# A change to a kernel

A Trainium2 kernel in raw Bass. Each change is traced through the code before it is run; then its result is given, and at the end why.

## The inputs

The reference program's inputs, by name, type and shape:

~~~text
x: float32 [8, 64, 512]
ctx_4096: float32 [8, 1601, 512]
L0_xattn_Wq_d: float32 [512, 64]
L0_xattn_W_qk: float32 [64, 512]
L0_xattn_Wkv_d: float32 [512, 32]
L0_xattn_Wv_u: float32 [32, 512]
L0_attn_freqs_cos: float32 [1, 64]
L0_attn_freqs_sin: float32 [1, 64]
L0_attn_wq: float32 [4096, 512]
L0_attn_wk: float32 [1024, 512]
L0_attn_wv: float32 [1024, 512]
L0_attn_wo: float32 [512, 4096]
L0_attn_k_cache: float32 [128, 32, 8, 128]
L0_attn_v_cache: float32 [128, 32, 8, 128]
L0_attn_block_idx: int32 [16]
L0_ffn_w1: float32 [1792, 512]
L0_ffn_mean_w1: float32 [1792, 512]
L0_ffn_w2: float32 [512, 1792]
L0_ffn_mean_w2: float32 [512, 1792]
L0_ffn_w3: float32 [1792, 512]
L0_ffn_mean_w3: float32 [1792, 512]
~~~

## The kernel

This version passes the check below. Parts that the changes do not touch are left out, as marked.

~~~python
from contextlib import ExitStack
import concourse.bass as bass
from concourse import mybir
F32 = mybir.dt.float32
F32R = mybir.dt.float32r
I32 = mybir.dt.int32
ALU = mybir.AluOpType
ACT = mybir.ActivationFunctionType
AX = mybir.AxisListType
P = 128
BANK = 512
BATCH, SEQ, DIM = 8, 64, 512
TOK = BATCH * SEQ
TT = TOK // P
DC = DIM // P
EPS = 1e-5
XH, LQ, LKV, XHD = 16, 64, 32, 32
NCTX = 1601
FULL = NCTX // P
TAIL = NCTX - FULL * P
KT = FULL + 1
XQ = XH * SEQ
QTILES = XQ // P
GROUPS = P // LKV
PER_GROUP = FULL // GROUPS
MAIN = PER_GROUP * P
SHIFT = 3 * LKV
STACK = SHIFT + 1
OW = XHD + 1
# ... lines 30 to 32 left out
BLOCK, NBLK, TOPK = 32, 128, 16
NSEL = TOPK * BLOCK
ST = NSEL // P
KEYS = NSEL + SEQ
HALF = KEYS // 2
# ... lines 38 to 40 left out
SLOTS = 3
# ... lines 42 to 44 left out
def wait(eng, sem, count):
    if isinstance(count, int) and count <= 0:
        return
    eng.wait_ge(sem, count)
def stand_alone(eng, core):
    eng.wait_ge(core.first_stage, 1)
class Core:
    def __init__(self, nc, ctx, arg, out):
        self.nc, self.ctx, self.arg, self.out = nc, ctx, arg, out
        self.address = {}
        self.psum = ctx.enter_context(nc.psum_tensor("psum", [P, 8, BANK], F32))
# ... lines 56 to 67 left out
    def over(self, name, shape, dt, old, skip=0):
        return self.nc.alloc_sbuf_tensor_at(name, shape, dt, offset=self.address[old] + skip)
    def sem(self, name, ctx=None):
        return (ctx or self.ctx).enter_context(self.nc.semaphore(name))
class LayerNorm:
    def __init__(self, core, name, ctx, parts=None, exact=None, exact_tokens=0, first_bank=0, normed=None, banks=None):
        self.core, self.parts, self.exact, self.exact_tokens, self.first_bank = core, parts, exact, exact_tokens, first_bank
# ... lines 75 to 91 left out
    def bank(self, j):
# ... lines 93 to 115 left out
    def rest_variance(self, dve):
        for j in range(1, TT):
            dve.bn_stats(self.stats[:, j, :], self.core.x[:, j, :]).then_inc(self.s_stats, 1)
        for j in range(1, TT):
            dve.wait_ge(self.s_stats, j + 1)
            dve.bn_aggr(self.mean_var[:, j, :], self.stats[:, j, :]).then_inc(self.s_agg, 1)
        dve.wait_ge(self.s_agg, TT)
        dve.tensor_scalar(self.rstd[:, 1:TT], self.mean_var[:, 1:TT, 1], EPS, None, ALU.add).then_inc(self.s_var, 1)
    def rest_root(self, act):
        act.wait_ge(self.s_var, 2)
        act.activation(self.rstd[:, 1:TT], self.rstd[:, 1:TT], ACT.Sqrt).then_inc(self.s_root, 1)
    def rest_normalise(self, dve):
        dve.wait_ge(self.s_root, 2)
        dve.reciprocal(self.rstd[:, 1:TT], self.rstd[:, 1:TT]).then_inc(self.s_rstd, 1)
        dve.wait_ge(self.s_rstd, 2)
        for j in range(1, TT):
            dve.tensor_scalar(self.normed[:, j, :], self.core.x[:, j, :], self.mean_var[:, j, 0:1],
                              self.rstd[:, j:j + 1], ALU.subtract, ALU.mult).then_inc(self.s_norm, 1)
# ... lines 134 to 152 left out
    def tile_turn(self, pe, j):
        pe.wait_ge(self.s_norm, j + 1)
        for c in range(DC):
            mm = pe.transpose(self.core.psum[:, self.bank(j), c * P:(c + 1) * P],
# ... lines 157 to 164 left out
    def tile_low(self, dve, j):
        dve.wait_ge(self.s_high, j + 1)
        cols = slice(j * P, (j + 1) * P)
# ... lines 168 to 172 left out
    def turn(self, pe):
        for j in range(TT):
            pe.wait_ge(self.s_norm, j + 1)
            for c in range(DC):
                mm = pe.transpose(self.core.psum[:, self.first_bank + j, c * P:(c + 1) * P],
# ... lines 178 to 188 left out
    def low_parts(self, dve):
        for j in range(TT):
            dve.wait_ge(self.s_tr, j + 1)
            dve.wait_ge(self.s_high, j + 1)
            cols = slice(j * P, (j + 1) * P)
# ... lines 194 to 196 left out
    ctx = core.arg["ctx"]
# ... lines 198 to 200 left out
    ctx = core.arg["ctx"]
    for c in range(DC):
        sp.dma_start(ctx_t[0][:, c, :], ctx[0:1, :, c, :].rearrange("a p n -> (a p) n")).then_inc(done[c], 16)
def gather_cache(core, sp, index):
    keys_by_feature = core.cache[:, 0].rearrange("p t c -> p (t c)")
    width = NKV * BLOCK
    for n in range(TOPK):
        blk = sp.value_load(index[0:1, n:n + 1], min_val=0, max_val=NBLK - 1)
        sp.dma_start(keys_by_feature[:, n * width:(n + 1) * width],
                     core.arg["k_cache"][bass.ds(blk, 1)].rearrange("a d c -> (a d) c")).then_inc(core.cache_in, 16)
        rows = slice((n * BLOCK) % P, (n * BLOCK) % P + BLOCK)
# ... lines 212 to 214 left out
def load_kv_weights(core, kv, sp, g):
    for k, name in enumerate(("wk", "wv")):
        sp.dma_start(kv["by_feature"][:, g, k, :], core.arg[name][g]).then_inc(kv["in"][g], 16)
# ... lines 218 to 223 left out
def load_ffn_weights(core, raw, done, sp, c):
    for k, pair in enumerate((("w1", "mean_w1"), ("w3", "mean_w3"), ("w2", "mean_w2"))):
        for i, name in enumerate(pair):
            sp.dma_start(raw[:, k, i, :], core.arg[name][c * P:(c + 1) * P, :]).then_inc(done, 16)
PIECES = 4
PIECE_KEYS = 402
PIECE_AT = (0, 400, 800, NCTX - PIECE_KEYS)
PAIRS = PIECES // 2
MAXIMA = PAIRS * QTILES
UNITS = (KT + 1) // 2
ADDS = KT // 2
HALVES = 2 * KT
SCORE_BANKS = 3
U_BANK = 3
C_COPIES = 3 * (GROUPS + 1)
C_WIDTH = MAIN + TAIL
# ... lines 240 to 251 stand in the diff
    return (4, 6)[i % 2]
def rows_of(t):
    return P if t < FULL else TAIL
def tiles_of(u):
    return range(2 * u, min(2 * u + 2, KT))
def cross_attention(core, w, own):
    nc, arg, psum = core.nc, core.arg, core.psum
    ctx_t = w["ctx_t"]
    index = core.sb("index", [1, TOPK], I32, ctx=own)
    c_parts = core.sb("c_parts", [P, C_WIDTH], ctx=own)
    c_high = core.sb("c_high", [P, C_WIDTH], F32R, ctx=own)
    c_low = core.sb("c_low", [P, C_WIDTH], F32R, ctx=own)
    max_part = core.sb("max_part", [P, QTILES, PAIRS], ctx=own)
    probs = [core.sb(f"probs{i}", [P, XQ], ctx=own) for i in range(4)]
    sums = [core.sb(f"prob_sums{i}", [P, XQ], ctx=own) for i in range(ADDS)]
    u_all = core.sb("u_all", [P, 2, BANK], ctx=own)
    rden = core.sb("rden", [P, XH // 2], ctx=own)
    mixed = core.sb("mixed", [P, XH, XHD], ctx=own)
    w_raw = core.sb("w_raw", [P, 3, 2, PIECE], ctx=own)
# ... lines 271 to 286 stand in the diff
    s_wv = core.sem("value_weight_in", own)
    s_rot = core.sem("angles_in", own)
    s_zero = core.sem("zeroed", own)
    s_rest = core.sem("rest_zeroed", own)
# ... lines 291 to 293 left out
    s_cqsb = core.sem("cq_copied", own)
    s_q = core.sem("q_done", own)
    s_qhi = core.sem("q_high_done", own)
    s_qraw = core.sem("q_copied", own)
    s_qlo = [core.sem(f"q_low_done{i}", own) for i in range(2)]
    s_ctx = core.ctx_in
    s_idx = core.sem("index_in", own)
    s_raw = [core.sem(f"w_raw_in{i}", own) for i in range(3)]
    s_diff = core.sem("w_diff_done", own)
    s_abs = core.sem("w_abs_done", own)
    s_c = core.sem("compressed", own)
    s_cp = core.sem("c_parts_copied", own)
# ... lines 306 to 311 stand in the diff
    s_max = core.sem("max_part_done", own)
    s_neg = core.sem("max_negated", own)
    s_mt = core.sem("max_turned", own)
    s_shift = core.sem("shift_row_done", own)
# ... lines 316 to 327 left out
    flat = {n: arg[n].rearrange("r c -> (r c)").rearrange("(p f) -> p f", p=P) for pair in wnames for n in pair}
    def prob_buffer(b, t):
        return probs[(KT * b + t) % 4]
    def units_done(b, t):
        g = KT * b + t - 4
        return (g // KT) * UNITS + (g % KT) // 2 + 1 if g >= 0 else 0
    def pairs_summed(b, t):
# ... lines 335 to 346 stand in the diff
                          part[g * LKV:(g + 1) * LKV, 0:MAIN].bitcast(F32)).then_inc(s_ct, 16)
        eng.dma_start(c_t[row:row + LKV, b % 3, FULL * P:NCTX].bitcast(F32),
                      part[0:LKV, MAIN:C_WIDTH].bitcast(F32)).then_inc(s_ct, 16)
    with nc.Block() as block:
        @block.sync
        def _(sp):
            def load_pieces(k, i):
                wait(sp, s_abs, 3 * (k - 1) + i + 1)
                for j, n in enumerate(wnames[i]):
                    sp.dma_start(w_raw[:, i, j, :], flat[n][:, k * PIECE:(k + 1) * PIECE]).then_inc(s_raw[i], 16)
            def place_keys(b):
# ... lines 358 to 381 stand in the diff
                             arg["Wv_u"].rearrange("l (h d) -> l h d", h=XH)).then_inc(s_wv, 16)
            sp.dma_start(index[:, :], arg["block_idx"].rearrange("(a k) -> a k", a=1)).then_inc(s_idx, 16)
            sp.wait_ge(s_c, 1)
            load_context(core, ctx_t, sp, 2, 0)
            for i in range(3):
                load_pieces(0, i)
            place_keys(1)
            sp.wait_ge(s_c, 2)
            load_context(core, ctx_t, sp, 3, 1)
            for b in range(2, BATCH):
# ... lines 392 to 394 left out
                place_keys(b)
                if b + 2 < BATCH:
                    sp.wait_ge(s_c, b + 1)
                    load_context(core, ctx_t, sp, b + 2, b % 2)
# ... lines 399 to 403 left out
            for i in range(3):
                load_pieces(BATCH - 1, i)
        @block.gpsimd
        def _(pool):
            def difference(k, i):
                pool.wait_ge(s_raw[i], 32 * (k + 1))
                pool.tensor_tensor(w_raw[:, i, 0, :], w_raw[:, i, 0, :], w_raw[:, i, 1, :],
                                   ALU.subtract).then_inc(s_diff, 1)
            def add_pair(b, u):
                pool.wait_ge(s_exp, HALVES * b + 4 * u + 4)
                wait(pool, s_den, b)
                pool.tensor_tensor(sums[u][:, :], prob_buffer(b, 2 * u)[:, :], prob_buffer(b, 2 * u + 1)[:, :],
                                   ALU.add).then_inc(s_add, 1)
            def add_tail(b):
                pool.wait_ge(s_exp, HALVES * (b + 1))
                pool.wait_ge(s_add, (ADDS + 1) * b + ADDS)
                pool.tensor_tensor(sums[ADDS - 1][0:TAIL, :], sums[ADDS - 1][0:TAIL, :],
# ... lines 421 to 427 stand in the diff
            pool.wait_ge(s_zero, 1)
            pool.affine_select(out=core.ident[:, :], in_=core.ident[:, :], compare_op=ALU.not_equal, fill=1.0,
                               base=0, pattern=[[-1, P]], channel_multiplier=1).then_inc(s_mask, 1)
            pair = swap[:, :].rearrange("p (i e) -> p i e", e=2)
# ... lines 432 to 438 left out
            pool.memset(ones[:, :], 1.0).then_inc(s_rest, 1)
            pool.wait_ge(s_mask, 3)
            pool.wait_ge(s_rest, 1)
# ... lines 442 to 444 left out
            for n, base in enumerate((2 * LKV, 3 * LKV)):
                pool.wait_ge(s_mask, 3 + n)
                pool.memset(wv_u[base:base + 1, :, XHD:XHD + 1], 1.0).then_inc(s_mask, 1)
            pool.wait_ge(s_mask, 5)
            pool.memset(max_row[:, :, :], 0.0).then_inc(s_rest, 1)
            pool.wait_ge(s_rest, 2)
            pool.memset(c_t[0:SHIFT, :, NCTX:KT * P].bitcast(F32), 0.0).then_inc(s_rest, 1)
# ... lines 452 to 461 stand in the diff
                    pool.tensor_tensor(query_rows(j, odd, 2 * LKV, SHIFT), query_copy(j, odd),
                                       query_rows(j, odd, 0, LKV), ALU.subtract).then_inc(s_qlo[1], 1)
            pool.wait_ge(s_q, TT)
            pool.wait_ge(s_qlo[1], 2 * (TT - 1))
            for s in range(BATCH):
                for u in range(ADDS):
# ... lines 468 to 470 left out
                    if s == 0 and u == 0:
                        compressed_low(2)
                add_tail(s)
                if s + 3 < BATCH:
# ... lines 475 to 504 stand in the diff
                             core.ident[0:LKV, 0:LKV]).then_inc(s_nat, 1)
# ... lines 506 to 519 stand in the diff
                    pe.wait_ge(s_d, 2 * (b - 1))
                elif i == 3 and b == 1:
                    pe.wait_ge(s_cnat, 3)
                elif i == 3 and b > 1:
                    pe.wait_ge(s_mix, b - 1)
                else:
                    pe.wait_ge(s_max, MAXIMA * b + (2 if i == 2 else i - 1))
                for k in range(2):
                    at = PIECE_AT[2 * pair + k]
                    mm = pe.matmul(psum[:, bank + k, 0:PIECE_KEYS],
                                   q_t[0:SHIFT, b, 2 * qt:2 * qt + 2, :].rearrange("p h n -> p (h n)"),
                                   c_t[0:SHIFT, b % 3, at:at + PIECE_KEYS], start=True, stop=True)
                mm.then_inc(s_sa, 1)
            def turn_max(b):
                pe.wait_ge(s_neg, b + 1)
                for qt in range(QTILES):
                    mm = pe.transpose(psum[0:STACK, TURN_BANK + qt // 4, (qt % 4) * P:(qt % 4 + 1) * P], max_row[:, qt, :],
                                      core.ident[:, :])
                mm.then_inc(s_mt, 1)
            def scores(b, t):
                lhs = c_t[0:STACK, b % 3, t * P:t * P + rows_of(t)]
                rhs = q_t[0:STACK, b, :, :].rearrange("p h n -> p (h n)")
                for half in range(2):
                    n = HALVES * b + 2 * t + half
                    wait(pe, s_exp, n - SCORE_BANKS + 1)
# ... lines 545 to 548 left out
            def values(b, u):
# ... lines 550 to 554 left out
                for half in range(2):
                    cols = slice(half * BANK, (half + 1) * BANK)
                    for odd, t in enumerate(tiles):
                        at = 2 * LKV * half + LKV * odd
                        mm = pe.matmul(psum[at:at + LKV, U_BANK, :], c_nat[0:rows_of(t), b % 3, t, :],
                                       prob_buffer(b, t)[0:rows_of(t), cols],
                                       start=(u == 0), stop=(t + 2 >= KT))
                mm.then_inc(s_pv, 1)
            def denominators(b):
                if b + 3 < BATCH:
                    pe.wait_ge(s_cnat, b + 4)
                elif b + 1 < BATCH:
                    pe.wait_ge(s_max, MAXIMA * (b + 2) - 1)
                else:
                    pe.wait_ge(s_d, 2 * b)
                for k in range(ADDS // 2):
                    pe.wait_ge(s_add, (ADDS + 1) * b + (2 * k + 2 if k < ADDS // 2 - 1 else ADDS + 1))
                    for half in range(2):
                        for odd in range(2):
                            at = 2 * LKV * half + LKV * odd
                            mm = pe.matmul(psum[at:at + LKV, DEN_BANK, :], ones[:, :],
                                           sums[2 * k + odd][:, half * BANK:(half + 1) * BANK],
                                           start=(k == 0), stop=(k == ADDS // 2 - 1))
                mm.then_inc(s_den, 1)
            def mix(b):
                if b + 2 < BATCH:
                    pe.wait_ge(s_max, MAXIMA * (b + 2) + 1)
                elif b + 1 < BATCH:
                    pe.wait_ge(s_shift, BATCH)
# ... lines 584 to 587 left out
                for j in range(XH // 2):
                    for half in range(2):
                        mm = pe.matmul(psum[half * SEQ:(half + 1) * SEQ, MIX_BANK, j * OW:(j + 1) * OW],
                                       u_all[:, half, j * SEQ:(j + 1) * SEQ], wv_u[:, half * (XH // 2) + j, :],
                                       start=True, stop=True)
                mm.then_inc(s_o, 1)
# ... lines 594 to 602 stand in the diff
                pe.wait_ge(s_cqsb, 1 if j == 0 else 2)
                if j == 1:
# ... lines 605 to 639 stand in the diff
            for b in range(BATCH):
                lead = b + 1 < BATCH
                if lead:
                    max_scores(b + 1, 0)
                for u in range(UNITS - 2):
# ... lines 645 to 647 left out
                    if b == 0 and u == 0:
                        compress(2)
# ... lines 650 to 674 left out
            mix(BATCH - 1)
        @block.scalar
        def _(act):
            def exponential(b, t):
                rows = rows_of(t)
                for half in range(2):
                    n = HALVES * b + 2 * t + half
                    act.wait_ge(s_sb, n + 1)
                    if half == 0:
                        wait(act, s_pv, units_done(b, t))
                        wait(act, s_add, pairs_summed(b, t))
                    act.activation(prob_buffer(b, t)[0:rows, half * BANK:(half + 1) * BANK],
                                   psum[0:rows, n % SCORE_BANKS, :], ACT.Exp, scale=XSCALE).then_inc(s_exp, 1)
# ... lines 688 to 698 stand in the diff
                act.activation(q_t[SHIFT:STACK, b, :, :].rearrange("p (a h) n -> p a (h n)", a=2),
                               psum[SHIFT:STACK, TURN_BANK:TURN_BANK + 2, :], ACT.Copy).then_inc(s_shift, 1)
            def abs_sum(k, i):
                act.wait_ge(s_diff, 3 * k + i + 1)
                act.activation(w_raw[:, i, 0, :], w_raw[:, i, 0, :], ACT.Abs,
                               accum_out=core.abs_sum[:, k:k + 1, i]).then_inc(s_abs, 1)
            def copy_den(b):
                act.wait_ge(s_den, b + 1)
                wait(act, s_o, b)
                for half in range(2):
                    act.activation(u_all[2 * LKV:P, half, :],
                                   psum[half * 2 * LKV:(half + 1) * 2 * LKV, DEN_BANK, :],
                                   ACT.Copy).then_inc(s_d, 1)
# ... lines 712 to 718 stand in the diff
                    act.activation(query_rows(j, odd, 0, 2 * LKV), query_bank(j, odd, 2 * LKV),
                                   ACT.Copy).then_inc(s_qhi, 1)
            def queries_copied(j):
                if j == TT - 1:
                    act.wait_ge(s_qlo[1], 2)
# ... lines 724 to 749 stand in the diff
            for b in range(BATCH):
                for t in range(KT):
                    exponential(b, t)
                    if t == 1 and b > 0:
# ... lines 754 to 756 left out
                    if t == 2 and b == 0:
                        compressed(2)
                        compressed_high(2)
                abs_sum(b, 1)
                abs_sum(b, 2)
                if b + 3 < BATCH:
                    compressed(b + 3)
                if b + 1 < BATCH:
                    shift_row(b + 1)
                if b + 3 < BATCH:
# ... lines 767 to 769 left out
        def _(dve):
            def take_max(b, i):
                qt, pair = divmod(i, PAIRS)
                bank = max_bank(i)
                dve.wait_ge(s_sa, MAXIMA * b + i + 1)
                if i == 0:
                    wait(dve, s_neg, b)
                dve.tensor_reduce(max_part[:, qt, pair:pair + 1], psum[:, bank:bank + 2, 0:PIECE_KEYS],
                                  AX.XY, ALU.max).then_inc(s_max, 1)
            def negate_max(b):
                dve.wait_ge(s_max, MAXIMA * (b + 1))
                wait(dve, s_mt, b)
                dve.tensor_reduce(max_row[:, :, SHIFT], max_part[:, :, :], AX.X, ALU.max,
                                  negate=True).then_inc(s_neg, 1)
            def place_values(b):
                bank = NATURAL_BANK[b]
                dve.wait_ge(s_nat, b + 1)
                wait(dve, s_pv, UNITS * (b - 2))
                dve.tensor_copy(c_nat[:, b % 3, 0:FULL, :].rearrange("p (g i) l -> p i g l", g=GROUPS),
                                psum[:, bank, 0:MAIN].rearrange("p (i g l) -> p i g l", i=PER_GROUP, g=GROUPS))
                dve.tensor_copy(c_nat[0:TAIL, b % 3, FULL, :],
                                psum[0:TAIL, bank, MAIN:MAIN + LKV]).then_inc(s_cnat, 1)
            def copy_u(b):
                dve.wait_ge(s_pv, UNITS * (b + 1))
                wait(dve, s_o, b)
                for half in range(2):
                    dve.tensor_copy(u_all[0:2 * LKV, half, :],
                                    psum[half * 2 * LKV:(half + 1) * 2 * LKV, U_BANK, :]).then_inc(s_u, 1)
            def update_x(b):
                rows = slice((b % 2) * SEQ, (b % 2 + 1) * SEQ)
# ... lines 800 to 803 left out
                wait(dve, s_x, b // 2)
                for half in range(2):
                    at = slice(half * SEQ, (half + 1) * SEQ)
                    mm = dve.tensor_tensor(mixed[rows, half * (XH // 2):(half + 1) * (XH // 2), :],
                                           out[at, :, 0:XHD],
                                           rden[at, :].unsqueeze(2).to_broadcast([SEQ, XH // 2, XHD]), ALU.mult)
                mm.then_inc(s_mix, 1)
# ... lines 811 to 815 left out
            def rope_matrix():
                dve.wait_ge(s_mask, 3)
                dve.wait_ge(s_rot, 4 * 16)
                dve.tensor_scalar(diag[:, :], core.ident[:, :], cos_col[:, 0:1], None, ALU.mult).then_inc(s_step, 1)
                dve.tensor_scalar(swap[:, :], swap[:, :], sin_col[:, 0:1], None, ALU.mult).then_inc(s_step, 1)
                dve.wait_ge(s_step, 2)
                dve.tensor_tensor(core.rope[:, :], diag[:, :], swap[:, :], ALU.add).then_inc(s_step, 1)
                dve.tensor_scalar(cos_col[:, :], cos_col[:, :], cos_col[:, 0:1], GSCALE, ALU.mult, ALU.mult).then_inc(s_step, 1)
                dve.tensor_scalar(sin_col[:, :], sin_col[:, :], sin_col[:, 0:1], GSCALE, ALU.mult, ALU.mult).then_inc(s_step, 1)
                dve.wait_ge(s_step, 5)
                dve.tensor_tensor(core.turn_square[:, :], cos_col[:, :], sin_col[:, :], ALU.add).then_inc(s_step, 1)
# ... lines 827 to 847 stand in the diff
                    take_max(b + 1, i)
                    if i == 1 and b > 0:
                        update_x(b - 1)
                    elif i == 1:
                        place_values(2)
# ... lines 853 to 858 left out
                if b + 3 < BATCH:
                    place_values(b + 3)
                copy_u(b)
            update_x(BATCH - 1)
            add_mixed(BATCH - 1)
            dve.wait_ge(s_x, BATCH // 2)
def rotated_keys(core, own, norm, kv, qo, xe, k_high, k_low, v_new):
    nc, arg, psum = core.nc, core.arg, core.psum
# ... lines 867 to 886 left out
    with nc.Block() as block:
# ... lines 888 to 895 left out
        def _(pe):
# ... lines 897 to 900 left out
            def new_token(g):
                pe.wait_ge(s_w[g], 32)
                wait(pe, s_nlo, g - 1)
                for c in range(DC):
                    mm = pe.matmul(psum[:, new_key_bank(g), 0:SEQ], kv_t[:, g, 0, c * P:(c + 1) * P], xe[:, c, :],
# ... lines 906 to 910 left out
                for c in range(DC):
                    mm = pe.matmul(psum[0:SEQ, new_value_bank(g), 0:P], xe[:, c, :], kv_t[:, g, 1, c * P:(c + 1) * P],
# ... lines 913 to 967 left out
def attention_and_ffn(core, own, qo, raw0, xh, xl, k_high, k_low, v_sel, v_new):
    nc, arg, psum = core.nc, core.arg, core.psum
# ... lines 970 to 974 left out
    probs = core.sb("head_probs", [P, TT, KEYS], ctx=own)
# ... lines 976 to 990 left out
    def over(name, shape, dtype, old, skip=0):
        return nc.alloc_sbuf_tensor_at(name, shape, dtype, offset=core.address[old] + skip)
    rows = 4 * DIM
# ... lines 994 to 1000 left out
    norm = LayerNorm(core, "norm3", own, parts=(xh, xl), normed=wq_nat)
    norm.offset = core.sb("norm3_offset", [P, TT], ctx=own)
    norm.s_offset = core.sem("norm3_offset_done", own)
# ... lines 1004 to 1041 left out
    with nc.Block() as block:
# ... lines 1043 to 1066 left out
        def _(pe):
            def queries(products):
                for k in products:
                    (a, b), c = PASSES[k // DC], k % DC
                    mm = pe.matmul(psum[:, 7, :], wq_t[a][:, c, :], (xh, xl)[b][:, c, :],
                                   start=(k == 0), stop=(k == 3 * DC - 1))
                if products[-1] == 3 * DC - 1:
                    mm.then_inc(s["q"], 1)
            def score(g, n, qt):
# ... lines 1076 to 1078 left out
                for half in range(2):
                    bank = 2 * (qt % 2) + half
                    keys = bass.ds(g * KEYS + half * HALF, HALF)
                    for step, (a, b) in enumerate(PASSES):
                        mm = pe.matmul(psum[:, bank, 0:HALF], q_t[a][:, qt * P:(qt + 1) * P],
                                       (k_high, k_low)[b][:, keys], start=(step == 0), stop=(step == 2))
                mm.then_inc(s["s"], 1)
            def turn_probs(g, i, qt):
                last = REP * g + i - 1
                bank = psum[:, turn_bank(qt), :]
# ... lines 1089 to 1098 left out
            def mix(last):
# ... lines 1100 to 1109 left out
                for t in range(ST):
                    mm = pe.matmul(psum[:, 6, :], value[0][:, t, :], probs_t[1][:, t, :],
                                   start=False, stop=(t == ST - 1))
                mm.then_inc(s["pv"], 1)
            def output(g, qt):
                bank = psum[:, turn_bank(qt), :]
# ... lines 1116 to 1119 left out
                for i in range(REP):
                    if i == REP - 1:
                        wait(pe, s["al"], REP * g)
                    for step, (a, b) in enumerate(PASSES):
                        mm = pe.matmul(bank, mixed_t[a][:, i, qt * P:(qt + 1) * P], wo_t[b][:, i, :],
# ... lines 1125 to 1156 left out
            def output_part(qt, heads):
                for i in heads:
                    if i >= REP - 2:
                        pe.wait_ge(s["al"], REP * (NKV - 1) + i + 1)
                    for step, (a, b) in enumerate(PASSES):
                        mm = pe.matmul(psum[:, qt, :], mixed_t[a][:, i, qt * P:(qt + 1) * P], wo_t[b][:, i, :],
# ... lines 1163 to 1165 left out
            def gate_products(c, k, cols):
                pe.wait_ge(s_wl, 3 * c + k + 1)
                for step, (a, b) in enumerate(PASSES):
                    for i in range(DC):
                        mm = pe.matmul(psum[:, gate_bank(c, k), cols], w_t[c % SLOTS][a][:, k, i * P:(i + 1) * P],
# ... lines 1171 to 1231 left out
            def queries_high(n):
                act.wait_ge(s["q"], n + 1)
                act.activation(q_t[0][:, :], psum[:, 7, :], ACT.Copy).then_inc(s["qh"], 1)
# ... lines 1235 to 1509 left out
def layer(nc, out, **arg):
    with ExitStack() as ctx:
        core = Core(nc, ctx, arg, out)
# ... lines 1513 to 1515 left out
                "ctx_t": [even_ctx, core.sb("ctx_t_odd", [P, DC, NCTX], ctx=own)],
                "wkv_d": core.sb("wkv_d", [P, DC, LKV], ctx=own),
# ... lines 1518 to 1520 left out
                "c_t": core.sb("c_t", [P, 3, KT * P], F32R, ctx=own),
# ... lines 1522 to 1527 left out
        with ExitStack() as own:
# ... lines 1529 to 1539 left out
            with ExitStack() as first:
# ... lines 1541 to 1544 left out
                xe = core.sb("new_tokens", [P, DC, SEQ], ctx=first)
                norm = LayerNorm(core, "norm2", first, parts=(xh, xl), exact=xe, exact_tokens=SEQ, first_bank=3)
                rotated_keys(core, first, norm, kv, qo, xe, k_high, k_low, v_new)
            attention_and_ffn(core, own, qo, raw0, xh, xl, k_high, k_low, v_sel, v_new)
INPUTS = {
    "x": "x", "ctx": "ctx_4096", "Wq_d": "L0_xattn_Wq_d", "W_qk": "L0_xattn_W_qk", "Wkv_d": "L0_xattn_Wkv_d",
    "Wv_u": "L0_xattn_Wv_u", "cos": "L0_attn_freqs_cos", "sin": "L0_attn_freqs_sin", "wq": "L0_attn_wq",
    "wk": "L0_attn_wk", "wv": "L0_attn_wv", "wo": "L0_attn_wo", "k_cache": "L0_attn_k_cache",
    "v_cache": "L0_attn_v_cache", "block_idx": "L0_attn_block_idx", "w1": "L0_ffn_w1",
    "mean_w1": "L0_ffn_mean_w1", "w2": "L0_ffn_w2", "mean_w2": "L0_ffn_mean_w2", "w3": "L0_ffn_w3",
    "mean_w3": "L0_ffn_mean_w3",
}
def context_by_feature(a):
# ... lines 1558 to 1563 stand in the diff
    return a.transpose(0, 3, 2, 1).reshape(NBLK, HD, NKV * BLOCK)
def gates_by_feature(a):
# ... lines 1566 to 1572 stand in the diff
           "w2": down_by_hidden, "mean_w2": down_by_hidden}
def kernel(**inputs):
    import numpy as _np
    import concourse.bacc as _bacc
# ... lines 1577 to 1580 left out
    for short, name in INPUTS.items():
        a = inputs[name]
        if short in LAYOUTS:
            a = LAYOUTS[short](_np.asarray(a))
# ... lines 1585 to 1588 left out
    out = nc.dram_tensor("out_0_dram", (BATCH, SEQ, DIM), F32, kind="ExternalOutput").ap()
# ... lines 1590 to 1592 left out
~~~

## The check

Each version is built for the chip and then run in the instruction-level simulator with its race detector on. The run must end, and the outputs must be finite and agree with the reference within bounds. A version can fail by a data race, a semaphore race, a deadlock, NaN or inf, wrong values, a read of memory that it has not written, or a refusal by the build. The simulator fills memory that was never written with NaN and refuses most reads of bytes that still belong to an earlier tile. The race detector takes semaphore waits and drains, with what follows from them, as order. Queue order serves between TensorE's matmuls and transposes, except in the row-tile case below; on another engine it does not order a compute instruction's write after an earlier compute instruction's read, whatever the distance. It also counts as data races, when nothing orders them, two engines on one PSUM bank and 32-partition quadrant, reads included; two matmuls from different row tiles of one tiling mode into one bank and quadrant; and two Pool instructions in which different Q7 cores both read or both write the same 16 partitions, the cores being counted from each operand's start partition. A wait on an engine's compute instruction covers its earlier compute instructions. Most reads of SBUF or PSUM bytes last written under another tensor's name are refused, padding included.

## Change 1, to the kernel above

~~~diff
--- before.py
+++ after.py
@@ -240,12 +240,13 @@
 DIFF_AT = (0, 1, 2)
 ABS_AT = 3
 COMPRESS_BANK = (4, 3, 6) + (4,) * (BATCH - 3)
-NATURAL_BANK = (5, 2, 7) + (5,) * (BATCH - 3)
+NATURAL_BANK = (2, 2, 7) + (5,) * (BATCH - 3)
 TURN_BANK, DEN_BANK, MIX_BANK = 6, 4, 6
 NORM1_BANK = (2, 3, 6, 7)
 LATENT_BANK = (2, 3)
-QUERY_BANK = (0, 0, 2, 0)
-QUERIES_AT = {4: 1, 7: 2, 10: 3}
+QUERY_BANK = (0, 0, 0, 2)
+QUERIES_AT = {8: 2, 11: 3}
+CONTEXT_AT = {2: (0,), 3: (1,), 4: (2,), 5: (3,), 6: (DC,)}
 def max_bank(i):
     if i < 2:
         return (6, 4)[i]
@@ -271,16 +272,16 @@
     ones, c_nat, c_t, max_row, q_t, wv_u = (w[k] for k in ("ones", "c_nat", "c_t", "max_row", "q_t", "wv_u"))
     xn_t = core.over("xn_t", [P, DC, TOK], F32, "prob_sums0")
     normed = core.over("norm1_normed", [P, TT, DIM], F32, "prob_sums2")
-    w_qk = core.over("w_qk", [LQ, XH, 2, LKV], F32, "prob_sums4")
-    cq_t = core.over("cq_t", [LQ, TOK], F32, "prob_sums5")
-    wq_d = core.over("wq_d", [P, DC, LQ], F32, "prob_sums5", 4 * TOK)
+    w_qk = core.over("w_qk", [2 * LQ, XH // 2, 2, LKV], F32, "prob_sums4")
+    cq_t = core.over("cq_t", [2 * LQ, TOK], F32, "prob_sums5")
+    wq_d = core.over("wq_d", [P, DC, 2, LQ], F32, "prob_sums5", 4 * TOK)
     norm = LayerNorm(core, "norm1", own, exact=xn_t, normed=normed, banks=NORM1_BANK)
     cos_col = core.sb("cos_col", [P, 1], ctx=own)
     sin_col = core.sb("sin_col", [P, 1], ctx=own)
     swap = core.sb("swap", [P, P], ctx=own)
     diag = core.sb("diag", [P, P], ctx=own)
     warm = core.sb("exp_table_warm", [P, 1], ctx=own)
-    s_in = [core.sem(f"x_in{j}", own) for j in range(TT)]
+    s_in = [core.sem(f"x_in{j}", own) for j in range(2)]
     s_ctx0 = [core.sem(f"ctx_first_in{c}", own) for c in range(DC)]
     s_wq = core.sem("query_weights_in", own)
     s_wkv = core.sem("latent_weight_in", own)
@@ -306,6 +307,9 @@
     s_chi = core.sem("c_high_done", own)
     s_clo = core.sem("c_low_done", own)
     s_ct = core.sem("c_stack_placed", own)
+    s_kh = core.sem("first_keys_high_done", own)
+    s_kl = core.sem("first_keys_low_done", own)
+    s_kt = core.sem("first_keys_doubled", own)
     s_nat = core.sem("natural_turned", own)
     s_cnat = core.sem("values_placed", own)
     s_sa = core.sem("max_scores_done", own)
@@ -335,12 +339,17 @@
         g = KT * b + t - 4
         return (g // KT) * (ADDS + 1) + (g % KT) // 2 + 1 if g >= 0 else 0
     def query_copy(j, odd):
-        return probs[(2 * (j - 1) + odd) % 4][0:LKV, :].rearrange("p (b h n) -> p b h n", b=2, h=XH // 2)
+        return sums[(2 * (j - 1) + odd) % 4][0:LKV, :].rearrange("p (b h n) -> p b h n", b=2, h=XH // 2)
     def query_bank(j, odd, rows):
         at, bank = 2 * LKV * odd, QUERY_BANK[j]
         return psum[at:at + rows, bank:bank + 2, :].rearrange("p k (h b n) -> p b (k h) n", b=2, n=SEQ)
     def query_rows(j, odd, first, last):
         return q_t[first:last, 2 * j:2 * j + 2, odd:XH:2, :]
+    def key_pieces():
+        bank = COMPRESS_BANK[0]
+        for g in range(GROUPS):
+            yield slice(g * LKV, (g + 1) * LKV), bank, slice(0, MAIN), slice(g * MAIN, (g + 1) * MAIN)
+        yield slice(0, LKV), bank, slice(MAIN, C_WIDTH), slice(FULL * P, NCTX)
     def place_part(eng, b, row, part):
         for g in range(GROUPS):
             eng.dma_start(c_t[row:row + LKV, b % 3, g * MAIN:(g + 1) * MAIN].bitcast(F32),
@@ -358,24 +367,18 @@
                 wait(sp, s_sb, HALVES * (b - 2))
                 sp.wait_ge(s_chi, b + 1)
                 place_part(sp, b, 0, c_high)
-                if b > 0:
-                    place_part(sp, b, 2 * LKV, c_high)
-                sp.wait_ge(s_clo, b + 1)
+                place_part(sp, b, 2 * LKV, c_high)
+                sp.wait_ge(s_clo, b)
                 place_part(sp, b, LKV, c_low)
             x = arg["x"].rearrange("b n e -> (b n) e")
-            def load_x(j):
-                sp.dma_start(core.x[:, j, :], x[j * P:(j + 1) * P, :]).then_inc(s_in[j], 16)
-            load_x(0)
-            sp.dma_start(wq_d[:, :, :], arg["Wq_d"].rearrange("(c p) q -> p c q", p=P)).then_inc(s_wq, 16)
-            qk = arg["W_qk"].rearrange("q (h l) -> q h l", h=XH)
-            for r in range(2):
-                sp.dma_start(w_qk[:, :, r, :], qk).then_inc(s_wq, 16)
+            sp.dma_start(core.x[:, 0, :], x[0:P, :]).then_inc(s_in[0], 16)
+            sp.dma_start(core.x[:, 1:TT, :], x[P:TOK, :].rearrange("(j p) e -> p j e", p=P)).then_inc(s_in[1], 16)
             sp.dma_start(w["wkv_d"][:, :, :], arg["Wkv_d"].rearrange("(c p) l -> p c l", p=P)).then_inc(s_wkv, 16)
             load_first_context(core, ctx_t, sp, s_ctx0)
-            for j in range(1, TT):
-                load_x(j)
             load_context(core, ctx_t, sp, 1, 1)
-            place_keys(0)
+            for col, angle in ((cos_col, arg["cos"]), (sin_col, arg["sin"])):
+                for odd in range(2):
+                    sp.dma_start(col[odd:P:2, 0:1], angle.rearrange("a i -> i a")).then_inc(s_rot, 16)
             sp.wait_ge(s_zero, 2)
             for base in (0, LKV):
                 sp.dma_start(wv_u[base:base + LKV, :, 0:XHD],
@@ -421,7 +424,7 @@
                                    prob_buffer(b, KT - 1)[0:TAIL, :], ALU.add).then_inc(s_add, 1)
             def compressed_low(b):
                 pool.wait_ge(s_chi, b + 1)
-                wait(pool, s_ct, 16 * C_COPIES * b)
+                wait(pool, s_ct, 16 * C_COPIES * (b - 1))
                 pool.tensor_tensor(c_low[:, :], c_parts[:, :], c_high[:, :], ALU.subtract).then_inc(s_clo, 1)
             pool.memset(core.ident[:, :], 0.0).then_inc(s_zero, 1)
             pool.memset(swap[:, :], 0.0).then_inc(core.first_stage, 1)
@@ -452,10 +455,9 @@
             pool.wait_ge(s_rest, 3)
             pool.memset(c_t[SHIFT:STACK, :, :].bitcast(F32), 1.0).then_inc(s_rest, 1)
             pool.wait_ge(s_rest, 4)
-            compressed_low(0)
-            compressed_low(1)
-            pool.wait_ge(s_clo, 2)
             for j in range(1, TT):
+                if j == 2:
+                    compressed_low(1)
                 pool.wait_ge(s_qhi, 2 * j + 2)
                 pool.wait_ge(s_qraw, j)
                 for odd in range(2):
@@ -475,30 +477,34 @@
                     compressed_low(s + 3)
         @block.tensor
         def _(pe):
-            def compress(b):
+            def compress(b, parts=range(DC + 1)):
                 bank = COMPRESS_BANK[b]
-                if b == 1:
-                    pe.wait_ge(s_cqsb, 2)
-                elif b == 2:
-                    pe.wait_ge(s_max, MAXIMA * (b - 1) + 1)
-                elif b > 2:
-                    pe.wait_ge(s_max, MAXIMA * (b - 1) - 1)
-                if b > 0:
-                    pe.wait_ge(s_ctx[b % 2], 16 * (b // 2 + b % 2))
-                for c in range(DC):
-                    if b == 0:
+                if parts[0] == 0:
+                    if b == 1:
+                        pe.wait_ge(s_cqsb, 2)
+                    elif b == 2:
+                        pe.wait_ge(s_max, MAXIMA * (b - 1) + 1)
+                    elif b > 2:
+                        pe.wait_ge(s_max, MAXIMA * (b - 1) - 1)
+                    if b > 0:
+                        pe.wait_ge(s_ctx[b % 2], 16 * (b // 2 + b % 2))
+                for c in parts:
+                    if b == 0 and c < DC:
                         pe.wait_ge(s_ctx0[c], 16)
-                    for g in range(GROUPS):
+                    for g in range(GROUPS if c < DC else 0):
                         pe.matmul(psum[g * LKV:(g + 1) * LKV, bank, 0:MAIN], w["wkv_d"][:, c, :],
                                   ctx_t[b % 2][:, c, g * MAIN:(g + 1) * MAIN], start=(c == 0), stop=(c == DC - 1))
-                for c in range(DC):
-                    for g in range(GROUPS):
-                        mm = pe.matmul(psum[g * LKV:(g + 1) * LKV, bank, MAIN:C_WIDTH], w["wkv_d"][:, c, :],
-                                       ctx_t[b % 2][:, c, FULL * P:NCTX], start=(c == 0), stop=(c == DC - 1))
-                mm.then_inc(s_c, 1)
+                if parts[-1] == DC:
+                    for c in range(DC):
+                        for g in range(GROUPS):
+                            mm = pe.matmul(psum[g * LKV:(g + 1) * LKV, bank, MAIN:C_WIDTH], w["wkv_d"][:, c, :],
+                                           ctx_t[b % 2][:, c, FULL * P:NCTX], start=(c == 0), stop=(c == DC - 1))
+                    mm.then_inc(s_c, 1)
             def natural(b):
                 bank = NATURAL_BANK[b]
                 pe.wait_ge(s_cp, b + 1)
+                if b == 1:
+                    pe.wait_ge(s_cnat, 1)
                 for i in range(PER_GROUP):
                     pe.transpose(psum[:, bank, i * P:(i + 1) * P], c_parts[:, i * P:(i + 1) * P], core.ident[:, :])
                 pe.transpose(psum[0:TAIL, bank, MAIN:MAIN + LKV], c_parts[0:LKV, MAIN:C_WIDTH],
@@ -506,14 +512,17 @@
             def max_scores(b, i):
                 qt, pair = divmod(i, PAIRS)
                 bank = max_bank(i)
-                if i == 0:
-                    pe.wait_ge(s_ct, 16 * C_COPIES * (b + 1))
+                if i == 0 and b == 0:
+                    pe.wait_ge(s_kl, GROUPS + 1)
+                    pe.wait_ge(s_kt, 1)
+                elif i == 0:
+                    pe.wait_ge(s_ct, 16 * C_COPIES * b)
                 if i == 0:
                     pe.wait_ge(s_qhi, 2 * (b // 2 + 1))
                     pe.wait_ge(s_qlo[b > 1], 2 * (b // 2 if b > 1 else 1))
                     wait(pe, s_shift, b)
                 elif i == 1 and b == 0:
-                    pe.wait_ge(s_cnat, 1)
+                    pe.wait_ge(s_cp, 1)
                 elif i == 1 and b == 1:
                     pe.wait_ge(s_max, MAXIMA - 1)
                 elif i == 1:
@@ -594,9 +603,10 @@
             def latent_queries(k):
                 a, b = ((0, 1), (1, TT))[k]
                 pe.wait_ge(norm.s_exact, b)
-                pe.wait_ge(s_wq, 3 * 16)
+                pe.wait_ge(s_wq, 4 * 16)
                 for c in range(DC):
-                    mm = pe.matmul(psum[0:LQ, LATENT_BANK[k], 0:(b - a) * P], wq_d[:, c, :], xn_t[:, c, a * P:b * P],
+                    mm = pe.matmul(psum[:, LATENT_BANK[k], 0:(b - a) * P],
+                                   wq_d[:, c, :, :], xn_t[:, c, a * P:b * P],
                                    start=(c == 0), stop=(c == DC - 1))
                 mm.then_inc(s_cq, 1)
             def queries(j):
@@ -605,35 +615,38 @@
                     pe.wait_ge(s_qhi, 2)
                     pe.wait_ge(s_qlo[0], 2)
                 elif j == 2:
+                    pe.wait_ge(s_qraw, 1)
+                elif j == 3:
                     pe.wait_ge(s_cp, 2)
                     pe.wait_ge(s_cnat, 2)
-                elif j == 3:
-                    pe.wait_ge(s_qraw, 1)
-                for h in range(0, XH, 2):
-                    mm = pe.matmul(psum[:, QUERY_BANK[j] + h // 8, (h // 2 % 4) * P:(h // 2 % 4 + 1) * P],
-                                   w_qk[:, h:h + 2, :, :], cq_t[:, j * P:(j + 1) * P], start=True, stop=True)
+                for h in range(0, XH // 2, 2):
+                    for r in range(2):
+                        rows = slice(r * LQ, (r + 1) * LQ)
+                        mm = pe.matmul(psum[:, QUERY_BANK[j] + r, h // 2 * P:(h // 2 + 1) * P],
+                                       w_qk[rows, h:h + 2, :, :], cq_t[rows, j * P:(j + 1) * P], start=True, stop=True)
                 mm.then_inc(s_q, 1)
             pe.wait_ge(s_mask, 1)
             norm.tile_turn(pe, 0)
             latent_queries(0)
             queries(0)
             pe.wait_ge(s_wkv, 16)
-            compress(0)
-            natural(0)
             for j in range(1, TT):
                 norm.tile_turn(pe, j)
+            compress(0)
             latent_queries(1)
+            natural(0)
+            queries(1)
             for i in range(MAXIMA):
                 max_scores(0, i)
-                if i == 1:
-                    compress(1)
-                if i == 3:
+                if i in CONTEXT_AT:
+                    compress(1, CONTEXT_AT[i])
+                if i == 7:
                     natural(1)
                 if i in QUERIES_AT:
                     queries(QUERIES_AT[i])
             turn_max(0)
             pe.wait_ge(s_qhi, 2 * TT)
-            pe.wait_ge(s_qlo[1], 2 * (TT - 1))
+            pe.wait_ge(s_qraw, TT - 1)
             pe.wait_ge(s_wv, 32)
             scores(0, 0)
             scores(0, 1)
@@ -688,11 +701,13 @@
             def compressed(b):
                 act.wait_ge(s_c, b + 1)
                 wait(act, s_nat, b)
-                wait(act, s_clo, b)
+                wait(act, s_clo, b - 1)
                 act.activation(c_parts[:, :], psum[:, COMPRESS_BANK[b], 0:C_WIDTH], ACT.Copy).then_inc(s_cp, 1)
             def compressed_high(b):
                 act.wait_ge(s_cp, b + 1)
-                wait(act, s_ct, 16 * C_COPIES * b)
+                wait(act, s_ct, 16 * C_COPIES * (b - 1))
+                if b == 1:
+                    act.wait_ge(s_kl, GROUPS + 1)
                 act.activation(c_high[:, :], c_parts[:, :], ACT.Copy).then_inc(s_chi, 1)
             def shift_row(b):
                 act.wait_ge(s_mt, b + 1)
@@ -712,7 +727,7 @@
             def latent_copied(k):
                 a, b = ((0, P), (P, TOK))[k]
                 act.wait_ge(s_cq, k + 1)
-                act.activation(cq_t[:, a:b], psum[0:LQ, LATENT_BANK[k], 0:b - a], ACT.Copy).then_inc(s_cqsb, 1)
+                act.activation(cq_t[:, a:b], psum[:, LATENT_BANK[k], 0:b - a], ACT.Copy).then_inc(s_cqsb, 1)
             def queries_high(j):
                 act.wait_ge(s_q, j + 1)
                 for odd in range(2):
@@ -724,26 +739,34 @@
                 for odd in range(2):
                     copied = act.activation(query_copy(j, odd), query_bank(j, odd, LKV), ACT.Copy)
                 copied.then_inc(s_qraw, 1)
-            for col, angle in ((cos_col, arg["cos"]), (sin_col, arg["sin"])):
-                for odd in range(2):
-                    act.dma_start(col[odd:P:2, 0:1], angle.rearrange("a i -> i a")).then_inc(s_rot, 16)
+            def first_keys():
+                act.wait_ge(s_c, 1)
+                act.activation(c_high[:, :], psum[:, COMPRESS_BANK[0], 0:C_WIDTH], ACT.Copy).then_inc(s_chi, 1)
+                for rows, bank, cols, keys in key_pieces():
+                    act.activation(c_t[0:LKV, 0, keys], psum[rows, bank, cols], ACT.Copy).then_inc(s_kh, 1)
+                act.wait_ge(s_kh, GROUPS + 1)
+                act.activation(c_t[2 * LKV:SHIFT, 0, 0:NCTX], c_t[0:LKV, 0, 0:NCTX], ACT.Copy).then_inc(s_kt, 1)
+            qk = arg["W_qk"].rearrange("q (h l) -> q h l", l=LKV)
+            for n in range(2):
+                act.dma_start(wq_d[:, :, n, :], arg["Wq_d"].rearrange("(c p) q -> p c q", p=P)).then_inc(s_wq, 16)
+            for n in range(2):
+                act.dma_start(w_qk[:, :, n, :], qk).then_inc(s_wq, 16)
             norm.tile_root(act, 0)
             norm.tile_exact(act, 0)
+            norm.rest_root(act)
             latent_copied(0)
             queries_high(0)
-            compressed(0)
-            compressed_high(0)
-            act.wait_ge(s_chi, 1)
-            place_part(act, 0, 2 * LKV, c_high)
-            norm.rest_root(act)
             for j in range(1, TT):
                 norm.tile_exact(act, j)
+            first_keys()
             latent_copied(1)
+            queries_high(1)
+            queries_copied(1)
             act.wait_ge(s_rest, 1)
             act.activation(warm[:, :], ones[:, 0:1], ACT.Exp)
             compressed(1)
             compressed_high(1)
-            for j in range(1, TT):
+            for j in range(2, TT):
                 queries_high(j)
                 queries_copied(j)
             shift_row(0)
@@ -827,21 +850,29 @@
             dve.wait_ge(s_in[0], 16)
             norm.tile_variance(dve, 0)
             norm.tile_normalise(dve, 0)
+            dve.wait_ge(s_in[1], 16)
+            norm.rest_variance(dve)
+            norm.rest_normalise(dve)
             for odd in range(2):
                 dve.wait_ge(s_qhi, odd + 1)
                 dve.tensor_tensor(query_rows(0, odd, 2 * LKV, SHIFT), query_bank(0, odd, LKV),
                                   query_rows(0, odd, 0, LKV), ALU.subtract).then_inc(s_qlo[0], 1)
-            rope_matrix()
-            for j in range(1, TT):
-                dve.wait_ge(s_in[j], 16)
-            norm.rest_variance(dve)
-            norm.rest_normalise(dve)
-            place_values(0)
+            dve.wait_ge(s_chi, 1)
+            for n, (rows, bank, cols, keys) in enumerate(key_pieces()):
+                dve.wait_ge(s_kh, n + 1)
+                dve.tensor_tensor(c_t[LKV:2 * LKV, 0, keys], psum[rows, bank, cols], c_high[rows, cols],
+                                  ALU.subtract).then_inc(s_kl, 1)
+            dve.wait_ge(s_kl, GROUPS + 1)
+            dve.wait_ge(s_kh, GROUPS + 1)
+            dve.tensor_copy(c_parts[:, :], psum[:, COMPRESS_BANK[0], 0:C_WIDTH]).then_inc(s_cp, 1)
             for i in range(MAXIMA):
                 take_max(0, i)
-                if i == 3:
+                if i == 0:
+                    place_values(0)
+                if i == 8:
                     place_values(1)
             negate_max(0)
+            rope_matrix()
             for b in range(BATCH):
                 lead = b + 1 < BATCH
                 for i in range(MAXIMA if lead else 0):
@@ -1558,6 +1589,8 @@
     return a.reshape(BATCH, NCTX, DC, P).transpose(0, 3, 2, 1)
 def heads_by_feature(a):
     return a.reshape(-1, HD, DC, P).transpose(0, 3, 2, 1).reshape(-1, P, DIM)
+def queries_by_half(a):
+    return a.reshape(LQ, 2, XH // 2 * LKV).transpose(1, 0, 2).reshape(2 * LQ, XH // 2 * LKV)
 def output_by_head(a):
     return a.T.reshape(NH, HD, DIM)
 def keys_by_feature(a):
@@ -1566,7 +1599,7 @@
     return a.reshape(CH, P, DC, P).transpose(0, 3, 2, 1).reshape(INTER, DIM)
 def down_by_hidden(a):
     return a.T
-LAYOUTS = {"ctx": context_by_feature,
+LAYOUTS = {"ctx": context_by_feature, "W_qk": queries_by_half,
            "wk": heads_by_feature, "wv": heads_by_feature, "wq": heads_by_feature, "wo": output_by_head,
            "k_cache": keys_by_feature,
            "w1": gates_by_feature, "mean_w1": gates_by_feature, "w3": gates_by_feature, "mean_w3": gates_by_feature,
~~~

### Trace

1. Hunks in order.
- Banks: `NATURAL_BANK[0]` goes from 5 to 2, `QUERY_BANK` becomes (0,0,0,2), `QUERIES_AT` {8:2, 11:3}, new `CONTEXT_AT`.
- `w_qk` [128,8,2,32], `cq_t` [128,512], `wq_d` [128,4,2,64]; `s_in` has two semaphores.
- New `s_kh`, `s_kl`, `s_kt`.
- `query_copy` moves from `probs` to `sums`; new `key_pieces`.
- SP: no `place_keys(0)`, wait `s_clo >= b`, one load for x tiles 1 to 3, angle loads moved here.
- Pool: `compressed_low(0)` removed, `s_ct` counts shifted, `compressed_low(1)` at j=2.
- PE: `compress` in parts, `natural(1)` waits `s_cnat`, new `max_scores` waits, 128-row latent, `queries` in two row tiles, new order, final wait on `s_qraw`.
- ACT: shifted counts, `first_keys`, weight loads.
- DVE: low keys, `c_parts` copy, `place_values` and `rope_matrix` moved.
- Host: `queries_by_half`.

2. Aliases. `sums[i]` holds 4096 bytes per partition. `xn_t` (8192 bytes) covers `prob_sums0` and 1, and `normed` (8192) covers 2 and 3 if allocation is contiguous. `w_qk` is 8·2·32·4 = 2048 bytes. `cq_t` is 2048 and `wq_d` is 2048 at skip 2048, together exactly 4096.
Does `query_copy` overwrite `xn_t` or `normed` while they are live? j=1 writes `sums[0]` and `sums[1]`. `queries_copied(1)` follows `queries_high(1)`, which waits `s_q >= 2`. `queries(1)` follows `latent_queries(1)`, the last reader of `xn_t`, on PE. j=2 writes `sums[2]` and `sums[3]` after `s_q >= 3`, later than every `tile_turn`. j=3 reuses `sums[0]` and `sums[1]` behind `act.wait_ge(s_qlo[1], 2)`. Pool reads each copy under its own name after `s_qraw >= j`. `add_pair` later writes `sums` after `pool.wait_ge(s_qlo[1], 2 * (TT - 1))`. These are all ordered.

3. New operands. `wq_d[:, c, :, :]` is 2×64 contiguous columns, giving 128 output partitions with the latent duplicated. `qk` is [128,8,32], and partition r·64+q holds heads 8r to 8r+7. Four ACT DMAs give `s_wq` = 64 = `4 * 16`. In `queries`, tile r writes bank `QUERY_BANK[j]+r`, so the two row tiles use different banks. Pair (8r+h, 8r+h+1) lands at column block h//2, which matches the old `h // 8`, `h // 2 % 4` layout that `query_bank` reads. Both operands start at partition r·64. The DVE subtraction has one PSUM input and one SBUF input, both on `rows`, so it does not have two SBUF inputs in different quadrants. The dim-0 sizes are 32 on all three operands.

4. Bank 4, batch 0. ACT writes `c_high` (`s_chi` 1), then five pieces (`s_kh` 1 to 5).
- Pieces 0 to 3 are on quadrants 0 to 3, and piece 4 reads `psum[0:32, 4, 384:449]`, quadrant 0 again.
- DVE piece n waits `s_kh >= n + 1`.
- For n=0, DVE reads `psum[0:32, 4, 0:384]` after `s_kh >= 1`.
- ACT piece 4 comes three instructions after ACT piece 0's successor, with no wait on `s_kl` in `first_keys`.

Is DVE piece 0 ordered against ACT piece 4? DVE piece 0 knows only `s_kh >= 1`. ACT piece 4's knowledge comes from `act.wait_ge(s_c, 1)` and earlier waits, all satisfied before DVE piece 0 exists. ACT first waits on `s_kl` in `compressed_high(1)`, far later. The pair is ScalarE and VectorE reading bank 4, quadrant 0, at disjoint columns.
The Trainium skill, "PSUM — Partial Sum Buffer", states that such a pair collides even when both read and the columns differ, and the check counts it as a data race. Pieces 1 to 3 are each alone on their quadrant after their wait, and DVE piece 4 waits `s_kh >= 5`, so only piece 0 is exposed. Every line of both loops is printed, and no wait orders this pair on any schedule.

5. Is that point reached? The earlier steps:
- Bank 2: `tile_turn(0)` writes it, and `latent_queries(0)` waits `norm.s_exact >= 1`.
- Bank 3: `tile_turn(1)` writes it, and `latent_queries(1)` waits `s_exact >= 4`.
- ACT `rest_root` waits `s_var >= 2`, which DVE gives after `s_in[1]`.
- DVE's query-low step waits `s_qhi`, given after `latent_copied(0)` and `queries(0)`. For odd=0 DVE reads partitions 0:32 while ACT reads 64:128, which are different quadrants.
- `tile_exact(1..3)` needs `tile_turn`, which needs `s_norm`, given before DVE's `s_qhi` wait.
- `compress(0)` needs only `s_wkv` and `s_ctx0`.

No cycle forms before `first_keys`. The `tile_exact` bodies are left out.

6. After the pieces.
- The `c_parts` copy waits `s_kl` and `s_kh` >= 5, then gives `s_cp` 1.
- `natural(0)` writes bank 2 after `s_cp >= 1`, which follows ACT's `latent_copied(0)` through `s_kh`.
- `queries(1)` waits `s_qlo[0] >= 2` before reusing banks 0 and 1.
- `max_scores(0,0)` waits `s_kl >= 5` and `s_kt >= 1`, so rows 0:96 of `c_t` slot 0 are written over 0:1601.
- `max_scores(0,1)` writes banks 4 and 5 after `s_cp >= 1`.

7. `compress(1)` in parts, bank 3. Parts at i=2 to 5 accumulate c=0 to 3, and i=6 does the tail and increments `s_c` to 2. Interleaved `max_scores` use banks 4 to 7, so their `start=True` does not clear bank 3's bits. The first part waits `s_cqsb >= 2`. `compressed(1)` waits `s_nat >= 1` before overwriting `c_parts`. That follows DVE's write through `s_cp`. `compressed_high(1)` waits `s_kl >= 5` before overwriting `c_high`. `natural(1)` at i=7 waits `s_cp >= 2` and `s_cnat >= 1`, and `place_values(0)` at DVE i=0 supplies the latter.

8. Cycle test for i=8 to 11.
- `queries(2)` waits `s_qraw >= 1`, given before `compressed(1)`.
- `place_values(1)` at DVE i=8 needs `s_nat >= 2`, given at PE i=7.
- `queries(3)` waits `s_cnat >= 2` for banks 2 and 3.
- Pool's `compressed_low(1)` needs `s_chi >= 2`, which ACT gives before `queries_high(2)`.

No deadlock appears.

9. Shifted counts. `C_COPIES` is 15, so each `place_keys` adds 240. After b=1 `s_ct` is 240, matching `16 * C_COPIES * b` in `max_scores(1,0)`. `compressed_high(2)` waits 240. `s_clo` is 1 after `compressed_low(1)`, matching SP's `s_clo >= b` and `compressed(2)`'s `b - 1`. The final PE wait `s_qraw >= 3` frees banks 2 and 3 from ACT's reads. The low query rows are still awaited per batch in `max_scores`.

10. Weighing. Steps 2, 3 and 5 to 9 close. Step 4 does not: VectorE's read of bank 4, quadrant 0, and ScalarE's tail copy from the same bank and quadrant have no semaphore between them on any schedule, and the run reaches them early. A build refusal of the new operands is possible but unsupported by the printed lines. The forecast is a PSUM bank conflict reported as a data race.

Verdict before the run: it fails with a data race (chance of passing: 6 in 100).

### Result

The version failed with a data race.

~~~text
PsumBankConflict: PSUM bank conflict (core 0): DVE READ(psum) and the earlier Activation READ(psum) both use PSUM bank 4, partitions 0-31, and nothing orders them: the earlier instruction is Activation instruction #19 and engine DVE is only synchronized with Activation instructions through #15.
Prior Instruction I-2681 : ACT Activation out=[dt.float32r@c_t_set+1536:[[4992, 32], [1, 65]]] in=[dt.float32@psum_set+2432:[[4096, 32], [1, 65]], 0, 1, 0] func=ActivationFunctionType.Copy  update:S[first_keys_high_done]++1
Current Instruction I-3499 : DVE TensorTensor wait:S[first_keys_high_done]>=1 out=[dt.float32r@c_t_set+159744:[[4992, 32], [1, 384]]] in=[dt.float32@psum_set+2048:[[4096, 32], [1, 384]], dt.float32r@c_high_set:[[449, 32], [1, 384]]] op=AluOpType.subtract  update:S[first_keys_low_done]++1
~~~

## Trying a fix

Step 4 found this: Activation #19 is the tail copy, #15 piece 0, all that `s_kh >= 1` covers for DVE. Both quadrant-0 copies must precede DVE's first piece. Also mended: Pool's `compressed_low(1)` and the query subtractions write partitions 64 to 95 from different cores without waits.

~~~diff
--- before.py
+++ after.py
@@ -348,7 +348,7 @@
     def key_pieces():
         bank = COMPRESS_BANK[0]
+        yield slice(0, LKV), bank, slice(MAIN, C_WIDTH), slice(FULL * P, NCTX)
         for g in range(GROUPS):
             yield slice(g * LKV, (g + 1) * LKV), bank, slice(0, MAIN), slice(g * MAIN, (g + 1) * MAIN)
-        yield slice(0, LKV), bank, slice(MAIN, C_WIDTH), slice(FULL * P, NCTX)
     def place_part(eng, b, row, part):
         for g in range(GROUPS):
@@ -458,5 +458,7 @@
             for j in range(1, TT):
                 if j == 2:
+                    pool.wait_ge(s_qlo[1], 2)
                     compressed_low(1)
+                    pool.wait_ge(s_clo, 1)
                 pool.wait_ge(s_qhi, 2 * j + 2)
                 pool.wait_ge(s_qraw, j)
@@ -860,5 +862,5 @@
             dve.wait_ge(s_chi, 1)
             for n, (rows, bank, cols, keys) in enumerate(key_pieces()):
-                dve.wait_ge(s_kh, n + 1)
+                dve.wait_ge(s_kh, max(n + 1, 2))
                 dve.tensor_tensor(c_t[LKV:2 * LKV, 0, keys], psum[rows, bank, cols], c_high[rows, cols],
                                   ALU.subtract).then_inc(s_kl, 1)
~~~

With the tail first, count 2 covers both quadrant-0 copies; each later DVE piece reads a quadrant ScalarE has left. The totals of five on `s_kh` and `s_kl` stay. The Pool waits count two earlier subtractions and one earlier `compressed_low`, so they add no cycle and separate the differing core mappings. The remaining risk is a fault the early stop hid, such as values in the new layout or an order inside left-out lines. Chance of passing: 80 in 100.

The patched version failed with a data race.

~~~text
RaceCondition: Single-core race (core 0)
WRITE(max_row) without proper synchronization with prior op WRITE(max_row) which is Pool instruction #15, but this WRITE is only synchronized with Pool instructions through #11.
Prior Instruction I-547 :  PL Memset wait:S[masks_done]>=5 out=[dt.float32@max_row_set:[[776, 128], [1, 776]]] mode=Const constant=0  update:S[rest_zeroed]++1
Current Instruction I-3552 : DVE TensorReduce wait:S[max_part_done]>=16 out=[dt.float32@max_row_set+96:[[776, 128], [97, 8]]] in=[dt.float32@max_part_set:[[16, 128], [2, 8], [1, 2]]] op=AluOpType.max axis=AxisListType.X negate=True  update:S[max_negated]++1
~~~

### A second try, on top of the first

The first fault is gone and one it hid now shows. DVE's `negate_max(0)` waits `s_max >= 16` and writes column `SHIFT` of `max_row`; Pool #15 is `pool.memset(max_row[:, :, :], 0.0)`, which raises `s_rest` to 2, while DVE knows Pool only through #11. Before the change the order came indirectly: `compressed_low(0)` followed `pool.wait_ge(s_rest, 4)`, SP's first key placement waited for `s_clo`, `max_scores(0, 0)` waited for `s_ct`, and DVE waited for `s_sa`. The change takes batch 0's keys through `s_kl` and `s_kt`, which carry nothing of Pool. A repair has to order the memset before the reduction: DVE waits for `s_rest >= 2` at batch 0. The batch 0 scores keep their order after the other memsets through `s_qraw >= 3`, since `queries_copied(3)` waits for `s_qlo[1]`.

~~~diff
--- before.py
+++ after.py
@@ -874,4 +874,5 @@
                 if i == 8:
                     place_values(1)
+            dve.wait_ge(s_rest, 2)
             negate_max(0)
             rope_matrix()
~~~

Pool itself waits for `s_rest >= 2` right after the memset, so that count covers it, and the increments to 3 and 4 follow that wait. Pool's setup needs nothing that comes after `negate_max(0)` on the printed lines, so no cycle arises. `turn_max(0)` inherits the order through `s_neg`. What remains is another order lost with batch 0's old path, or wrong values in a part the run had not reached. Chance of passing: 82 in 100.

The patched version passed the check.

The pass confirms that no reported race remains; the patched version was not run on a chip. It cures both faults. VectorE's first piece now waits for two copies instead of one. No run tested the two Pool waits alone. The first try's "must precede" is too strong: ScalarE could instead wait for `s_kl` before its tail copy. The second's "carry nothing of Pool" is false: `pe.wait_ge(s_mask, 1)` precedes `compress(0)`.

## Why change 1 failed

The rule is that two engines on one PSUM bank and 32-partition quadrant need an order, reads and disjoint columns included. The check states it, and so does the Trainium skill, "PSUM — Partial Sum Buffer". Before the change, ScalarE alone read batch 0's compressed keys out of bank 4, and the low parts were subtracted in SBUF.

The second fault falls under another rule: two engines' writes to the same bytes need a chain of waits, and a chain that ran through a removed path is lost with it.

A chip would be harmed whenever the two PSUM reads overlap in time: the same page gives `PSUM_COLLISION`, status 1004 and mostly wrong data for the readers (not run for this kernel).

The trace in hindsight. Step 4 decided the first failure and holds: it named the pair, the bank and the quadrant. The runs also settle step 5's reachability and step 10's doubt about a build refusal. Step 2 rested on contiguous allocation of `sums`, step 5 on the left-out `bank` and `tile_exact` bodies.

Step 10's claim that steps 5 to 9 close went too far. No step asked what else the removed wait for `s_ct` in `max_scores(0, 0)` had ordered, and the second run showed the `max_row` memset left without an order before `negate_max(0)`.

The other pair that the steps missed is Pool's `compressed_low(1)` between query subtractions whose output starts at partition 64. The removed `pool.wait_ge(s_clo, 2)` had kept such instructions apart. The first try mended it before any run reported it, so the printed lines alone show that fault. The pass supports what steps 6 to 9 say of counts and deadlock, for the patched version.

To carry over. When two engines work through pieces of one PSUM bank with a per-piece semaphore count, list each piece's quadrant and check every later piece of the leading engine against the follower's current one. A tail piece that returns to an earlier quadrant needs an order against the other engine's accesses there, even at disjoint columns. When a change removes a wait or a path, also list every pair of accesses that the old path ordered indirectly, and find the chain that orders each of them now.
